# A change to a kernel

A Trainium2 kernel in raw Bass. Each change is traced through the code before it is run; then its result is given, and at the end why.

## The inputs

The reference program's inputs, by name, type and shape:

~~~text
L0_attn_x: float32 [8, 512, 256]
L0_attn_Wq: float32 [256, 256]
L0_attn_bq: float32 [256]
L0_attn_Wk: float32 [256, 256]
L0_attn_bk: float32 [256]
L0_attn_Wv: float32 [256, 256]
L0_attn_bv: float32 [256]
L0_attn_Wo: float32 [256, 256]
L0_attn_bo: float32 [256]
L0_attn_W1: float32 [256, 1024]
L0_attn_b1: float32 [1024]
L0_attn_W2: float32 [1024, 256]
L0_attn_b2: float32 [256]
L0_attn_ln1_w: float32 [256]
L0_attn_ln1_b: float32 [256]
L0_attn_ln2_w: float32 [256]
L0_attn_ln2_b: float32 [256]
L0_ffn_W_r: float32 [256, 256]
L0_ffn_W_k: float32 [256, 256]
L0_ffn_W_v: float32 [256, 256]
L0_ffn_mu_r: float32 [256]
L0_ffn_mu_k: float32 [256]
L0_c: float32 [8, 256]
L0_wmod: float32 [256, 1536]
~~~

## The kernel

This version passes the check below. Parts that the changes do not touch are left out, as marked.

~~~python
from contextlib import ExitStack
import concourse.bass as bass
from concourse import mybir
F32 = mybir.dt.float32
F32R = mybir.dt.float32r
BF16 = mybir.dt.bfloat16
F16 = mybir.dt.float16
I16 = mybir.dt.int16
ALU = mybir.AluOpType
ACT = mybir.ActivationFunctionType
AX = mybir.AxisListType
P = 128
EPS = 1e-5
DMA = 16
def hold(eng, sem, value):
    if value > 0:
        eng.wait_ge(sem, value)
class Banks:
    def __init__(self, banks):
        self.banks, self.free, self.at = banks, [], {}
    def take(self, key, sem, value):
        n, k = len(self.free), len(self.banks)
        self.at[key] = self.banks[n % k]
        self.free.append((sem, value))
        return self.at[key], self.free[n - k] if n >= k else (sem, 0)
def adaln_block(nc, x, w_attn, w_ff1, w_ff2, w_mix, w_mod, c_t, cols, bo, b2, out):
    B, L, D = x.shape
    NT = L // P
    KC = D // P
    FF = w_ff1.shape[1]
    MF = FF // P
    HD = 16
    HQ = 4
# ... lines 34 to 39 stand in the diff
    SR, MR = 96, 100
    NU, NG = 2 * B, 8 * B
    ctx = ExitStack()
    with ctx:
        def sb(name, shape, dt=F32):
            return ctx.enter_context(nc.sbuf_tensor(name, shape, dt))
        def sem(name):
            return ctx.enter_context(nc.semaphore(name))
        scratch = nc.dram_tensor("mod_rows", (B, 4, D), F32, kind="Internal").ap()
        bias_rows = nc.dram_tensor("bias_rows", (1, 2 * D), F32, kind="Internal").ap()
        wa_hi, wa_lo = sb("wa_hi", [P, KC, 3 * D], F32R), sb("wa_lo", [P, KC, 3 * D], F32R)
        wo = sb("wo", [P, KC, D])
        w1_hi, w1_lo = sb("w1_hi", [P, KC, FF], F32R), sb("w1_lo", [P, KC, FF], F32R)
# ... lines 53 to 59 stand in the diff
        bias_k = sb("bias_k", [P, 2, 2])
        bias_1 = sb("bias_1", [P, MF])
        cv = sb("cv", [P, KC])
        sct = sb("sct", [P, KC, B])
        mod_t = sb("mod_t", [P, B, 4])
        row_b = sb("row_b", [P, 2, D])
        m_t = sb("m_t", [64, P], F16)
        col_s, col_v = sb("col_s", [P, KC]), sb("col_v", [P, KC])
        peak, bound = sb("peak", [P, 3]), sb("bound", [P, 2])
        inv_s, scale_s = sb("inv_s", [P, 2]), sb("scale_s", [P, 3])
        bias_sq = sb("bias_sq", [P, 4])
        pick = sb("pick", [P, 2])
        xa = sb("xa", [P, NT, D])
        mod_a = sb("mod_a", [P, 2, D])
        h = [sb(f"h{i}", [P, NT, D]) for i in range(3)]
        cx = sb("cx", [P, NT, P])
        st_x, mv_x = sb("st_x", [P, NT, 6]), sb("mv_x", [P, NT, 2])
        st_h, mv_h = sb("st_h", [P, NT, 6]), sb("mv_h", [P, NT, 2])
        st_b, mv_b = sb("st_b", [P, 2, 6]), sb("mv_b", [P, 2, 2])
        st_c, mv_c = sb("st_c", [P, 2, 6]), sb("mv_c", [P, 2, 2])
        ve_x, rs_x = sb("ve_x", [P, NT]), sb("rs_x", [P, NT])
        ve_h, rs_h, nb_h = sb("ve_h", [P, NT]), sb("rs_h", [P, NT]), sb("nb_h", [P, NT])
        ve_b, rs_b, nb_b = sb("ve_b", [P, 2]), sb("rs_b", [P, 2]), sb("nb_b", [P, 2])
        ve_c, rs_c, nb_c = sb("ve_c", [P, 2]), sb("rs_c", [P, 2]), sb("nb_c", [P, 2])
        at_hi, at_lo = sb("at_hi", [P, KC, L], F32R), sb("at_lo", [P, KC, L], F32R)
        qt_hi, qt_lo = sb("qt_hi", [P, L], F16), sb("qt_lo", [P, L], F16)
        kt_hi, kt_lo = sb("kt_hi", [P, 2 * L], F16), sb("kt_lo", [P, 2 * L], F16)
        ct = sb("ct", [P, KC, L])
        q_st = sb("q_st", [P, 2, HQ, L], F16)
        k_st = sb("k_st", [P, 2, HQ, 2 * L], F16)
        vn = sb("vn", [P, NT, 4, HQ * VW], F16)
        v_blk = sb("v_blk", [P, 2, 8, 2, HQ * VW], F16)
        nmax = sb("nmax", [P, 2, HQ, NT])
        p32 = [sb(f"p32_{i}", [P, PW]) for i in range(2)]
        p_hi = [sb(f"p_hi{i}", [P, 7 * GW], F16) for i in range(2)]
        p_lo = [sb(f"p_lo{i}", [P, 7 * GW], F16) for i in range(2)]
        rsum = sb("rsum", [P, NT, 2])
        x1 = sb("x1", [P, NT, D])
        x2 = sb("x2", [P, NT, D])
        mod_g, mod_o = sb("mod_g", [P, D]), sb("mod_o", [P, D])
        nrm_b, nrm_c = sb("nrm_b", [P, 2, D]), sb("nrm_c", [P, 2, D])
        bt_hi, bt_lo = sb("bt_hi", [P, KC, 2 * P], F32R), sb("bt_lo", [P, KC, 2 * P], F32R)
        hid = sb("hid", [P, MF, 2 * P])
        h3 = sb("h3", [P, KC, 2 * P + 1])
        mixed = sb("mixed", [P, 3, KC, 2 * P])
        dif, xr, xk = mixed[:, 0, :, :], mixed[:, 1, :, :], mixed[:, 2, :, :]
# ... lines 106 to 112 stand in the diff
        x_t = x.rearrange("b (t p) c -> b p t c", p=P)
        out_t = out.rearrange("b (t p) c -> b p t c", p=P)
        s_x, s_moda = sem("x_in"), sem("moda_in")
        s_vin = [sem(f"v_in_{i}") for i in range(2)]
        s_stk = [sem(f"stacks_{j}") for j in range(HQ)]
        s_max = sem("max_in")
        s_xb = [sem(f"x2_in_{i}") for i in range(2)]
        s_modg, s_modo, s_out = sem("modg_in"), sem("modo_in"), sem("out_s")
        s_xst, s_xmv, s_xve, s_rsx, s_h1, s_h2 = (sem(n) for n in ("xst", "xmv", "xve", "rsx", "h1", "h2"))
        s_hst, s_hmv, s_hve, s_hrs, s_nbh, s_xa = (sem(n) for n in ("hst", "hmv", "hve", "hrs", "nbh", "xa_s"))
        s_tr1, s_ath, s_atl = sem("tr1"), sem("ath"), sem("atl")
        s_qk, s_qh, s_ql, s_kc, s_kh, s_kl = (sem(n) for n in ("qk", "qh", "ql", "kc_s", "kh", "kl"))
        s_v, s_v1, s_v3 = (sem(n) for n in ("v", "v1", "v3"))
        s_mxm, s_mov, s_mx, s_mtt, s_mt, s_ml = (sem(n) for n in ("mxm", "mov", "mx", "mtt", "mt", "ml"))
        s_st, s_ex, s_sel, s_ph, s_plv, s_plp = (sem(n) for n in ("st", "ex", "sel", "ph", "plv", "plp"))
        s_av, s_cs, s_cx, s_ctr, s_ct = (sem(n) for n in ("av", "cs", "cx_s", "ctr", "ct_s"))
        s_wo, s_x1 = sem("wo_s"), sem("x1_s")
        s_bst, s_bmv, s_bve, s_brs, s_nbb, s_n2 = (sem(n) for n in ("bst", "bmv", "bve", "brs", "nbb", "n2"))
        s_tr2, s_bth, s_btl, s_f1, s_gl = (sem(n) for n in ("tr2", "bth", "btl", "f1", "gl"))
        s_f2, s_y, s_yg, s_x2 = sem("f2"), sem("y"), sem("yg"), sem("x2_s")
        s_cst, s_cmv, s_cve, s_crs, s_nbc, s_n3 = (sem(n) for n in ("cst", "cmv", "cve", "crs", "nbc", "n3"))
        s_tr3, s_h3, s_zc, s_dif, s_xr, s_xk = (sem(n) for n in ("tr3", "h3_s", "zc", "dif_s", "xr_s", "xk_s"))
        s_rm, s_r, s_km, s_rl, s_ka, s_vb, s_o1, s_o2, s_o3 = (sem(n) for n in ("rm", "r", "km", "rl", "ka_s", "vb", "o1", "o2", "o3"))
        s_col, s_ctin, s_mod0, s_mod1, s_wa, s_wo_in, s_rows, s_w1, s_wb, s_w2 = (sem(n) for n in (
            "in_col", "in_ct", "in_mod0", "in_mod1", "in_wa", "in_wo", "in_rows", "in_w1", "in_wb", "in_w2"))
        s_top, s_gates, s_ones = sem("top_out"), sem("gates_out"), sem("ones_in")
        s_rout, s_rin, s_hb, s_b2 = sem("row_out"), sem("row_in"), sem("hb"), sem("b2_s")
        s_pool, s_sct, s_half, s_silu, s_modm, s_mtop = (sem(n) for n in ("pool0", "sct_s", "half_s", "silu", "modm", "mtop"))
        s_bm, s_bq, s_cv, s_ro, s_row, s_pick, s_bk = (sem(n) for n in ("bm", "bq_s", "cv_s", "ro", "row_s", "pick_s", "bk"))
        s_wah, s_wal, s_gm, s_cm, s_b1m, s_gate, s_modt, s_b1 = (sem(n) for n in (
# ... lines 143 to 149 stand in the diff
            if j in LOW_V:
                return s_plv, len(LOW_V) * u + LOW_V.index(j) + 1
            return s_plp, (4 - len(LOW_V)) * u + j - sum(v < j for v in LOW_V) + 1
        ct_in = cx[:, 0, 0:KC * B].rearrange("p (k b) -> p k b", k=KC)
        stage_a = mixed[:, :, :, :].rearrange("p o k n -> p (o k n)").rearrange("p (k n) -> p k n", k=KC)
        stage_1 = hid[:, :, :].rearrange("p m n -> p (m n)").rearrange("p (k n) -> p k n", k=KC)
        wmod_v = [t.rearrange("p (k a) c -> p k (a c)", k=KC) for t in (x1[:, :, :], w2[:, 0:4, :], w2[:, 4:8, :])]
        mod_row, mod_x = x2[0:B, :, :], [mod_g[0:B, :], mod_o[0:B, :]]
        rowf = tr[0:1, :]
        one_even, one_odd = k_st[0:16, 1, 0, 0:L], k_st[0:16, 1, 0, L:2 * L]
        squares, ones = ct[:, :, :], cx[:, 1, :]
        squares_v = kc[:, :].rearrange("p (k n) -> p k n", k=KC)
        pa, pm, pg, pc, pb, pr, pn, pv = psum[3], psum[7], psum[6], psum[7], psum[5], psum[4], psum[2], psum[5]
        def turns():
            for u in range(NU):
                yield u, u // 2, u % 2 == 0
        def batch(n):
            return 0 <= n < B
        def half_batch(i):
            return 0 <= i < NU
        block = ctx.enter_context(nc.Block())
        @block.tensor
        def _(e):
            def max_rows(u):
# ... lines 174 to 180 stand in the diff
                if not 0 <= u < NU:
                    return
                n, half = divmod(u, 2)
                for i in range(2):
                    c0 = i * D + half * P
                    bank, free = ring_s.take(("qk", u, i), *((s_ql, u + 1), (s_kc, u + 1))[i])
                    e.wait_ge(s_atl, 2 * (n + 1))
                    if u == 0:
                        e.wait_ge(s_wal, KC)
                    hold(e, *free)
                    for k in range(KC):
                        e.matmul(bank[:, :], wa_hi[:, k, c0:c0 + P], at_hi[:, k, :], start=(k == 0), stop=False)
                        e.matmul(bank[:, :], wa_hi[:, k, c0:c0 + P], at_lo[:, k, :], start=False, stop=False)
                        last = e.matmul(bank[:, :], wa_lo[:, k, c0:c0 + P], at_hi[:, k, :], start=False, stop=(k == KC - 1))
                    last.then_inc(s_qk, 1)
            def values(n, t2):
                if not batch(n):
                    return
                bank, free = ring_s.take(("v", n, t2), s_v3, 2 * n + t2 + 1)
                e.wait_ge(s_atl, 2 * (n + 1))
                if n == 0:
                    e.wait_ge(s_wvl, KC)
                hold(e, *free)
                for i in range(2):
                    ts = slice((2 * t2 + i) * P, (2 * t2 + i + 1) * P)
                    dst = bank[:, i * D:(i + 1) * D]
                    for k in range(KC):
                        e.matmul(dst, at_hi[:, k, ts], wa_hi[:, k, 2 * D:3 * D], start=(k == 0), stop=False)
                        e.matmul(dst, at_hi[:, k, ts], wa_lo[:, k, 2 * D:3 * D], start=False, stop=False)
                        last = e.matmul(dst, at_lo[:, k, ts], wa_hi[:, k, 2 * D:3 * D], start=False, stop=(k == KC - 1))
                last.then_inc(s_v, 1)
# ... lines 212 to 227 stand in the diff
                if n == 0:
                    e.wait_ge(s_pool, POOL_CONST)
                for k in range(KC):
                    bank, free = ring_s.take(("tr1", n, k), s_atl, 2 * n + k + 1)
                    e.wait_ge(s_xa, 4 * (n + 1))
                    hold(e, *free)
                    for t in range(NT):
                        last = e.transpose(bank[:, t * P:(t + 1) * P], xa[:, t, k * P:(k + 1) * P], ident[:, :])
                    last.then_inc(s_tr1, 1)
            def scores(gp, first, last_):
                if not 0 <= gp < NG:
                    return
                u, j = divmod(gp, 4)
                half = u % 2
                for i in range(first, last_):
                    bank, free = ring_s.take(("st", gp, i), s_ex, 4 * gp + i + 1)
                    if gp == 0 and i == 0:
                        e.wait_ge(s_ones, 4 * DMA)
                    if i == 0:
                        e.wait_ge(s_max, DMA * (u + 1))
                        e.wait_ge(s_stk[j], 6 * DMA * (u + 1))
                    hold(e, *free)
                    c0 = 0
                    for s in ((2 * i, 2 * i + 1) if i < 3 else (7, 6)):
                        w = min(QW, L - s * KW)
                        last = e.matmul(bank[:, c0:c0 + w], k_st[0:MR, half, j, s * P:(s + 1) * P],
# ... lines 254 to 256 left out
            def context(gp):
# ... lines 258 to 261 left out
                bank, free = ring_c.take(("av", gp), s_cx, gp + 1)
# ... lines 263 to 267 left out
                hold(e, *free)
                for t in range(NT):
                    dst = bank[:, t * 2 * VW:(t + 1) * 2 * VW].rearrange("p (a w) -> p a w", a=2)
                    pieces = [(p, s, c, v0) for p, v0 in ((p_hi[slot], 0), (p_lo[slot], HD))
                              for s, c in ((2 * t - 2, P), (2 * t - 1, KW), (2 * t, 0), (2 * t + 1, -KW)) if s >= 0]
                    for i, (p, s, c, v0) in enumerate(pieces):
                        c += {6: 6 * GW + KW, 7: 6 * GW}[s] if s > 5 else s * GW
                        last = e.matmul(dst[:, :, v0:VW], p[:, c:c + P], v_blk[:, half, s, :, j * VW + v0:(j + 1) * VW],
                                        start=(i == 0), stop=(i == len(pieces) - 1))
                last.then_inc(s_av, 1)
            def transposes_c(u):
                if not 0 <= u < NU:
                    return
                bank, free = ring_s.take(("ctr", u), s_ct, u + 1)
                e.wait_ge(s_cx, 4 * (u + 1))
                hold(e, *free)
                for t in range(NT):
                    last = e.transpose(bank[:, t * P:(t + 1) * P], cx[:, t, :], ident[:, :])
                last.then_inc(s_ctr, 1)
            def out_project(i):
# ... lines 288 to 290 left out
                bank, free = ring_s.take(("wo", i), s_x1, i + 1)
# ... lines 292 to 294 left out
                hold(e, *free)
                for t in range(2):
                    ts = slice((2 * t2 + t) * P, (2 * t2 + t + 1) * P)
                    dst = bank[:, t * D:(t + 1) * D]
                    for k in range(KC):
                        last = e.matmul(dst, ct[:, k, ts], wo[:, k, :], start=(k == 0), stop=(k == KC - 1))
                last.then_inc(s_wo, 1)
            def transposes_b(i):
                if not half_batch(i):
                    return
                bank, free = ring_b.take(("tr2", i), s_btl, i + 1)
                e.wait_ge(s_n2, 2 * (i + 1))
                hold(e, *free)
                for k in range(KC):
                    for t in range(2):
                        last = e.transpose(bank[:, (2 * k + t) * P:(2 * k + t + 1) * P], nrm_b[:, t, k * P:(k + 1) * P], ident[:, :])
                last.then_inc(s_tr2, 1)
            def up(i, first, last_):
                if not half_batch(i):
                    return
                for m2 in range(first, last_):
                    bank, free = ring_b.take(("f1", i, m2), s_gl, 8 * i + 2 * m2 + 2)
# ... lines 317 to 319 left out
                    hold(e, *free)
                    for m in (2 * m2, 2 * m2 + 1):
                        ms = slice(m * P, (m + 1) * P)
                        dst = bank[:, (m % 2) * 2 * P:(m % 2 + 1) * 2 * P]
                        for k in range(KC):
                            e.matmul(dst, w1_hi[:, k, ms], bt_hi[:, k, :], start=(k == 0), stop=False)
                            e.matmul(dst, w1_hi[:, k, ms], bt_lo[:, k, :], start=False, stop=False)
                            last = e.matmul(dst, w1_lo[:, k, ms], bt_hi[:, k, :], start=False, stop=(k == KC - 1))
                    last.then_inc(s_f1, 1)
            def down(i, t):
                if not half_batch(i):
                    return
                if t == 0:
                    bank, free = ring_f.take(("f2", i), s_y, i + 1)
                    e.wait_ge(s_gl, 8 * (i + 1))
                    e.wait_ge(s_w2, DMA)
                    hold(e, *free)
                dst = ring_f.at["f2", i][:, t * D:(t + 1) * D]
                for m in range(MF):
                    last = e.matmul(dst, hid[:, m, t * P:(t + 1) * P], w2[:, m, :], start=(m == 0), stop=(m == MF - 1))
                if t == 1:
                    last.then_inc(s_f2, 1)
            def transposes_d(i):
                if not half_batch(i):
                    return
                bank, free = ring_b.take(("tr3", i), s_h3, 2 * (i + 1))
                e.wait_ge(s_n3, 2 * (i + 1))
                hold(e, *free)
                for k in range(KC):
                    for t in range(2):
                        last = e.transpose(bank[:, (2 * k + t) * P:(2 * k + t + 1) * P], nrm_c[:, t, k * P:(k + 1) * P], ident[:, :])
                last.then_inc(s_tr3, 1)
            def receptance(i):
                if not half_batch(i):
                    return
                bank, free = ring_b.take(("r", i), s_r, i + 1)
                e.wait_ge(s_xr, 2 * (i + 1))
                e.wait_ge(s_wb, DMA)
                hold(e, *free)
                for t in range(2):
                    for k in range(KC):
                        last = e.matmul(bank[:, t * D:(t + 1) * D], xr[:, k, t * P:(t + 1) * P], wb[:, k, 0:D],
                                        start=(k == 0), stop=(k == KC - 1))
                last.then_inc(s_rm, 1)
            def keys(i):
                if not half_batch(i):
                    return
                bank, free = ring_b.take(("k", i), s_rl, i + 1)
                e.wait_ge(s_xk, 2 * (i + 1))
                hold(e, *free)
                for m in range(KC):
                    for k in range(KC):
                        last = e.matmul(bank[:, m * 2 * P:(m + 1) * 2 * P], wb[:, k, D + m * P:D + (m + 1) * P], xk[:, k, :],
                                        start=(k == 0), stop=(k == KC - 1))
                last.then_inc(s_km, 1)
            def values_b(i):
                if not half_batch(i):
                    return
                bank, free = ring_b.take(("vb", i), s_o1, i + 1)
                e.wait_ge(s_ka, i + 1)
                hold(e, *free)
                for t in range(2):
                    for k in range(KC):
                        last = e.matmul(bank[:, t * D:(t + 1) * D], ka[:, k, t * P:(t + 1) * P], wb[:, k, 2 * D:3 * D],
                                        start=(k == 0), stop=(k == KC - 1))
                last.then_inc(s_vb, 1)
            def setup_first():
                e.wait_ge(s_silu, 1)
                e.wait_ge(s_mod0, DMA)
                for k in range(KC):
                    last = e.matmul(pa[:, :], sct[:, k, 0:1].broadcast_to([P, P]), wmod_v[0][:, k, :], start=(k == 0), stop=(k == KC - 1))
# ... lines 391 to 405 left out
            def setup_peak():
                e.wait_ge(s_sq, 2 * KC)
                e.wait_ge(s_pool, 1)
# ... lines 409 to 420 left out
            def setup_mod_rest():
                e.wait_ge(s_mod1, 2 * DMA)
                e.wait_ge(s_silu, 1)
                for i, src in enumerate((wmod_v[1][:, :, 0:D], wmod_v[2][:, :, D:2 * D])):
# ... lines 425 to 428 left out
                for j, src in enumerate((wmod_v[1][:, :, D:2 * D], wmod_v[2][:, :, 0:D])):
# ... lines 430 to 449 left out
            maxima(0, 0)
            maxima(0, 1)
            values(0, 0)
            maxima(0, 2)
            values(0, 1)
            maxima(0, 3)
            project(1)
            max_rows(0)
            for b in range(B):
# ... lines 459 to 465 left out
                maxima(u + 1, 0)
# ... lines 467 to 475 left out
                maxima(u + 1, 1)
# ... lines 477 to 480 left out
                maxima(u + 1, 2)
# ... lines 482 to 486 left out
                maxima(u, 3)
# ... lines 488 to 499 left out
                maxima(u + 1, 0)
# ... lines 501 to 508 left out
                maxima(u + 1, 1)
# ... lines 510 to 516 left out
                maxima(u + 1, 2)
# ... lines 518 to 521 left out
                maxima(u + 1, 3)
# ... lines 523 to 563 left out
            values_b(NU - 2)
            transposes_d(NU - 1)
            keys(NU - 1)
            receptance(NU - 1)
            values_b(NU - 1)
        @block.scalar
        def _(e):
            def max_copy(u):
                if not 0 <= u < NU:
                    return
                e.wait_ge(s_mtt, u + 1)
                hold(e, s_max, DMA * u)
                e.activation(m_t[0:32, :], ring_s.at["mt", u][0:32, 0:P], ACT.Copy).then_inc(s_mt, 1)
            def max_send(u):
                if not 0 <= u < NU:
                    return
                e.wait_ge(s_ml, u + 1)
                hold(e, s_st, 16 * (u - 1))
                e.dma_start(q_st[SR:MR, u % 2, :, :], m_t[:, :]).then_inc(s_max, DMA)
            def high_qk(u):
                if not 0 <= u < NU:
                    return
                m = u % 2
# ... lines 587 to 593 stand in the diff
                e.wait_ge(s_qk, 2 * u + 2)
                for a in range(2):
                    e.activation(kt_hi[:, a:2 * L:2], ring_s.at["qk", u, 1][:, :], ACT.Identity, bias=bias_k[:, m, a:a + 1],
                                 scale=pick[:, a:a + 1]).then_inc(s_kh, 1)
                e.activation(kc[:, :], ring_s.at["qk", u, 1][:, :], ACT.Identity, bias=bias_q[:, 2 * m + 1:2 * m + 2]).then_inc(s_kc, 1)
            def split_v(n, t2):
                if not batch(n):
                    return
                if n == 0 and t2 == 0:
                    e.wait_ge(s_vones, 1)
                parts = vn[:, 2 * t2:2 * t2 + 2, :, :].rearrange("p t q (j w) -> p t (q j) w", w=VW)
                e.wait_ge(s_v, 2 * n + t2 + 1)
                hold(e, s_vin[0], 4 * DMA * n)
                hold(e, s_vin[1], 4 * DMA * n)
                e.activation(parts[:, :, :, HD:2 * HD], ring_s.at["v", n, t2][:, :].rearrange("p (t v d) -> p t v d", t=2, d=HD),
                             ACT.Copy).then_inc(s_v1, 1)
            def exps(gp, first, last_):
                if not 0 <= gp < NG:
                    return
                for i in range(first, last_):
                    w = 2 * QW if i < 3 else QW
                    e.wait_ge(s_st, 4 * gp + i + 1)
                    if i == 0 and gp >= 2:
# ... lines 617 to 619 left out
                    e.activation(p32[gp % 2][:, i * 2 * QW:i * 2 * QW + w], ring_s.at["st", gp, i][:, 0:w], ACT.Exp,
# ... lines 621 to 637 left out
            def high_a(n):
                if not batch(n):
                    return
                for k in range(KC):
# ... lines 642 to 644 left out
                    e.activation(at_hi[:, k, :], ring_s.at["tr1", n, k][:, :], ACT.Copy).then_inc(s_ath, 1)
            def context_t(u):
# ... lines 647 to 650 left out
                e.activation(ct[:, u % 2, :], ring_s.at["ctr", u][:, :], ACT.Copy).then_inc(s_ct, 1)
# ... lines 652 to 659 left out
            def high_b(i):
# ... lines 661 to 664 left out
                e.activation(bt_hi[:, :, :], ring_b.at["tr2", i][:, :].rearrange("p (k n) -> p k n", k=KC), ACT.Copy).then_inc(s_bth, 1)
            def gelu(i, first, last_):
                if not half_batch(i):
                    return
                for m in range(first, last_):
# ... lines 670 to 674 left out
                    e.activation(hid[:, m, :], ring_b.at["f1", i, m // 2][:, (m % 2) * 2 * P:(m % 2 + 1) * 2 * P],
# ... lines 676 to 684 left out
            def modulate(i):
# ... lines 686 to 691 left out
                for k in range(KC):
                    e.activation(h3[:, k, 1:2 * P + 1], ring_b.at["tr3", i][:, k * 2 * P:(k + 1) * 2 * P], ACT.Identity,
                                 bias=mod_t[:, n, k:k + 1], scale=mod_t[:, n, KC + k:KC + k + 1]).then_inc(s_h3, 1)
            def square(i):
# ... lines 696 to 698 left out
                e.activation(xk, ring_b.at["k", i][:, :].rearrange("p (k n) -> p k n", k=KC), ACT.Relu).then_inc(s_rl, 1)
                e.wait_ge(s_rl, i + 1)
                e.activation(ka, xk, ACT.Square).then_inc(s_ka, 1)
            def gate(i):
# ... lines 703 to 706 left out
                e.activation(tr[:, :], ring_b.at["r", i][:, :], ACT.Tanh, scale=0.5).then_inc(s_r, 1)
# ... lines 708 to 731 left out
            def load_ones():
                e.wait_ge(s_pool, POOL_ONES)
                for half in range(2):
                    for a, src in enumerate((one_even, one_odd)):
# ... lines 736 to 847 left out
        def _(e):
# ... lines 849 to 881 left out
            def low_a(n):
                if not batch(n):
                    return
                for k in range(KC):
                    e.wait_ge(s_ath, 2 * n + k + 1)
                    e.tensor_tensor(at_lo[:, k, :], ring_s.at["tr1", n, k][:, :], at_hi[:, k, :].bitcast(F32),
                                    ALU.subtract).then_inc(s_atl, 1)
            def low_qk(u):
                if not 0 <= u < NU:
                    return
                m = 2 * (u % 2)
                e.wait_ge(s_qh, u + 1)
                e.scalar_tensor_tensor(out=qt_lo[:, :], in0=ring_s.at["qk", u, 0][:, :], scalar=bias_q[:, m:m + 1],
                                       in1=qt_hi[:, :], op0=ALU.add, op1=ALU.subtract).then_inc(s_ql, 1)
                e.wait_ge(s_kc, u + 1)
                for a in range(2):
                    e.scalar_tensor_tensor(out=kt_lo[:, a:2 * L:2], in0=kc[:, :], scalar=pick[:, a:a + 1],
                                           in1=kt_hi[:, a:2 * L:2], op0=ALU.mult, op1=ALU.subtract).then_inc(s_kl, 1)
            def rest_v(n, t2):
                if not batch(n):
                    return
                parts = vn[:, 2 * t2:2 * t2 + 2, :, :].rearrange("p t q (j w) -> p t (q j) w", w=VW)
# ... lines 904 to 925 stand in the diff
                e.wait_ge(s_mt, u + 1)
                e.tensor_tensor(m_t[32:64, :], ring_s.at["mt", u][0:32, 0:P], m_t[0:32, :], ALU.subtract).then_inc(s_ml, 1)
            def low_p(gp):
                if not 0 <= gp < NG or gp % 4 not in LOW_V:
                    return
                e.wait_ge(s_ph, gp + 1)
                cut = lambda t: t[gp % 2][:, :].rearrange("p (n c) -> p n c", c=GW)[:, :, 0:QW]
                e.tensor_tensor(cut(p_lo), p32[gp % 2][:, :].rearrange("p (n c) -> p n c", c=QW), cut(p_hi),
                                ALU.subtract).then_inc(s_plv, 1)
            def normalise(gp):
                if not 0 <= gp < NG:
                    return
                u, j = divmod(gp, 4)
                bank = ring_c.at["av", gp][:, 0:8 * VW].rearrange("p (t a w) -> p t a w", t=NT, w=VW)
                csum = ring_c.at["av", gp][:, 8 * VW:8 * VW + NT * 2 * HD].rearrange("p (t a d) -> p t a d", t=NT, a=2)
                e.wait_ge(s_av, gp + 1)
                hold(e, s_cx, gp)
                e.reciprocal(rsum[:, :, :], bank[:, :, :, VW - 1])
                e.tensor_reduce(csum.rearrange("p t a d -> p (t a) d"),
                                ring_c.at["av", gp][:, 0:8 * VW].rearrange("p (v w) -> p v w", w=VW)[:, :, 0:2 * HD].rearrange(
                                    "p v (s d) -> p v d s", s=2), AX.X, ALU.add).then_inc(s_cs, 1)
                e.wait_ge(s_cs, gp + 1)
                hold(e, s_ctr, u)
                e.tensor_tensor(cx[:, :, :].rearrange("p t (a j d) -> p t a j d", a=2, d=HD)[:, :, :, j, :], csum,
                                rsum[:, :, :].rearrange("p t (a o) -> p t a o", o=1).broadcast_to([P, NT, 2, HD]),
                                ALU.mult).then_inc(s_cx, 1)
            def residual_a(i):
# ... lines 953 to 955 left out
                ts = slice(2 * t2, 2 * t2 + 2)
# ... lines 957 to 959 left out
                e.tensor_tensor(x1[:, ts, :], ring_s.at["wo", i][:, :].rearrange("p (t c) -> p t c", t=2), h[n % 3][:, ts, :],
# ... lines 961 to 966 left out
            def low_b(i):
# ... lines 968 to 970 left out
                e.tensor_tensor(bt_lo[:, :, :], ring_b.at["tr2", i][:, :].rearrange("p (k n) -> p k n", k=KC),
                                bt_hi[:, :, :].bitcast(F32), ALU.subtract).then_inc(s_btl, 1)
            def add_y(i):
                if not half_batch(i):
                    return
                ts = slice(2 * (i % 2), 2 * (i % 2) + 2)
                e.wait_ge(s_f2, i + 1)
                e.wait_ge(s_b2, i + 1)
                e.tensor_tensor(x1[:, ts, :], ring_f.at["f2", i][:, :].rearrange("p (t c) -> p t c", t=2), x1[:, ts, :],
                                ALU.add).then_inc(s_y, 1)
            def residual_b(i):
                if not half_batch(i):
                    return
                ts = slice(2 * (i % 2), 2 * (i % 2) + 2)
# ... lines 985 to 989 left out
            def mix(i):
# ... lines 991 to 995 left out
                for c_mu, dst, s_dst in ((c_mur, xr, s_xr), (c_muk, xk, s_xk)):
                    for k in range(KC):
                        e.scalar_tensor_tensor(out=dst[:, k, :], in0=dif[:, k, :], scalar=col[:, c_mu + k:c_mu + k + 1],
                                               in1=h3[:, k, 0:2 * P], op0=ALU.mult, op1=ALU.add).then_inc(s_dst, 1)
            def gated(i):
# ... lines 1001 to 1004 left out
                e.scalar_tensor_tensor(out=tr[:, :], in0=tr[:, :], scalar=1.0, in1=ring_b.at["vb", i][:, :],
                                       op0=ALU.add, op1=ALU.mult).then_inc(s_o1, 1)
            def output(i):
                if not half_batch(i):
                    return
                ts = slice(2 * (i % 2), 2 * (i % 2) + 2)
# ... lines 1011 to 1013 left out
            def setup_gates():
                e.wait_ge(s_gm, 1)
                n = 0
                for i, factor in enumerate((1.0, 0.5)):
                    src, row = pg[0:B, i * D:(i + 1) * D], mod_row[:, 2 + i, :]
                    hold(e, s_gate, 5 * i)
                    e.tensor_scalar(mod_x[0], src, 0.0, 2.0, ALU.is_ge, ALU.mult).then_inc(s_gate, 1)
# ... lines 1021 to 1044 left out
            def setup_peak():
                e.wait_ge(s_pn, 1)
                e.tensor_reduce(peak[:, 0:1], pn[:, :], AX.X, ALU.max).then_inc(s_peak, 1)
                e.tensor_reduce(peak[:, 1:2], pb[:, 8:12], AX.X, ALU.add).then_inc(s_peak, 1)
                e.tensor_reduce(peak[:, 2:3], pv[:, D:2 * D], AX.X, ALU.max).then_inc(s_peak, 1)
# ... lines 1050 to 1101 left out
            def setup_pick():
                e.wait_ge(s_pool, POOL_CONST - 1)
                e.tensor_reduce(pick[:, :], ident[:, :].rearrange("p (j a d) -> p a j d", a=2, d=HD), AX.XY, ALU.add).then_inc(s_pick, 1)
            def setup_ones():
                e.memset(vn[:, :, :, :], 1.0).then_inc(s_vones, 1)
            def setup_zeros():
                for t in (*p_hi, *p_lo):
                    last = e.memset(t[:, :], 0.0)
                last.then_inc(s_init, 1)
            setup_zeros()
            setup_pick()
            setup_silu()
            setup_ones()
            setup_first()
            stats_x(0)
            scale_x(0)
            shift_x(0)
            setup_attn()
            stats_h(0)
            setup_peak()
            setup_exp()
            setup_inv()
            low_a(0)
# ... lines 1125 to 1145 stand in the diff
                low_m(u)
                scale_x(b + 1)
                low_p(gp - 1)
                normalise(gp - 2)
# ... lines 1150 to 1157 stand in the diff
                stats_h(b + 1)
# ... lines 1159 to 1175 stand in the diff
                    setup_gates()
                    for k in range(KC):
                        e.wait_ge(s_w1h, k + 1)
                        e.scalar_tensor_tensor(out=w1_lo[:, k, :], in0=stage_1[:, k, :], scalar=col[:, c_ln2w + k:c_ln2w + k + 1],
                                               in1=w1_hi[:, k, :].bitcast(F32), op0=ALU.mult, op1=ALU.subtract).then_inc(s_w1l, 1)
                low_m(u + 1)
                low_p(gp + 3)
                normalise(gp + 2)
                low_qk(u + 2)
# ... lines 1185 to 1209 stand in the diff
            low_b(NU - 3)
            residual_b(NU - 4)
            normalise(NG - 2)
            gated(NU - 5)
            low_p(NG - 2)
            low_p(NG - 1)
            normalise(NG - 1)
            residual_a(NU - 2)
            stats_b(NU - 2)
            output(NU - 5)
            low_b(NU - 2)
            mix(NU - 4)
            add_y(NU - 3)
            residual_b(NU - 3)
            residual_a(NU - 1)
            stats_b(NU - 1)
            gated(NU - 4)
            output(NU - 4)
            mix(NU - 3)
            low_b(NU - 1)
            add_y(NU - 2)
            residual_b(NU - 2)
            gated(NU - 3)
# ... lines 1233 to 1242 left out
        def _(e):
# ... lines 1244 to 1283 left out
            def select(gp):
# ... lines 1285 to 1289 left out
                e.affine_select(out=tiles[:, :, 0:KW], in_=tiles[:, :, 0:KW], compare_op=ALU.is_ge, fill=0.0, base=1,
                                pattern=[[0, 7], [2, KW]], channel_multiplier=-1)
                c6 = 6 * QW + KW
                e.affine_select(out=p[:, c6:c6 + KW], in_=p[:, c6:c6 + KW], compare_op=ALU.is_ge, fill=0.0, base=1,
                                pattern=[[2, KW]], channel_multiplier=-1)
                e.affine_select(out=tiles[:, 0:6, 2 * KW:QW], in_=tiles[:, 0:6, 2 * KW:QW], compare_op=ALU.is_ge, fill=0.0, base=0,
                                pattern=[[0, 6], [-2, KW]], channel_multiplier=1).then_inc(s_sel, 1)
# ... lines 1297 to 1303 left out
            def bias_h(i):
# ... lines 1305 to 1307 left out
                rows = h[n % 3][:, 2 * t2:2 * t2 + 2, :]
                e.wait_ge(s_xa, 4 * (n + 1))
                e.wait_ge(s_rin, DMA)
                e.tensor_tensor(rows, rows, row_b[:, 0:1, :].broadcast_to([P, 2, D]), ALU.add).then_inc(s_hb, 1)
            def bias_x(i):
                if not half_batch(i):
                    return
                rows = x1[:, 2 * (i % 2):2 * (i % 2) + 2, :]
                e.wait_ge(s_n2, 2 * (i + 1))
                e.tensor_tensor(rows, rows, row_b[:, 1:2, :].broadcast_to([P, 2, D]), ALU.add).then_inc(s_b2, 1)
            def scale_y(i):
                if not half_batch(i):
                    return
                ts = slice(2 * (i % 2), 2 * (i % 2) + 2)
                e.wait_ge(s_y, i + 1)
                e.wait_ge(s_modg, DMA * (i // 2 + 1))
                e.tensor_tensor(x1[:, ts, :], x1[:, ts, :], mod_g[:, :].rearrange("p (o c) -> p o c", o=1).broadcast_to([P, 2, D]),
# ... lines 1325 to 1330 left out
                    e.memset(h3[:, :, 0:1], 0.0).then_inc(s_zc, 1)
                else:
                    e.wait_ge(s_h3, 2 * i)
                    e.tensor_copy(h3[:, :, 0:1], h3[:, :, 2 * P:2 * P + 1]).then_inc(s_zc, 1)
            def difference(i):
                if not half_batch(i):
                    return
                e.wait_ge(s_h3, 2 * (i + 1))
                hold(e, s_vb, i)
                e.tensor_tensor(dif, h3[:, :, 1:2 * P + 1], h3[:, :, 0:2 * P], ALU.subtract).then_inc(s_dif, 1)
            def scale_o(i):
                if not half_batch(i):
                    return
                rows = tr[:, :].rearrange("p (t c) -> p t c", t=2)
                e.wait_ge(s_o1, i + 1)
                e.wait_ge(s_modo, DMA * (i // 2 + 1))
                e.tensor_tensor(rows, rows, mod_o[:, :].rearrange("p (o c) -> p o c", o=1).broadcast_to([P, 2, D]),
                                ALU.mult).then_inc(s_o2, 1)
            def setup_inv():
                e.wait_ge(s_peak, 6)
                e.tensor_tensor(inv_s[:, :], bound[:, :], mhalf[:, 0:2], ALU.pow).then_inc(s_inv, 1)
            def setup_const():
# ... lines 1353 to 1365 stand in the diff
                e.memset(one_odd, 0.0).then_inc(s_pool, 1)
                e.wait_ge(s_pool, POOL_CONST + 2)
                e.memset(one_even[:, 0:L:2], -1.0).then_inc(s_pool, 1)
                e.memset(one_odd[:, 1:L:2], -1.0).then_inc(s_pool, 1)
            setup_const()
            setup_blocks()
            rstd_x(0)
            setup_ones()
            rstd_h(0)
            setup_inv()
            bias_h(0)
            for b in range(B):
                u, gp = 2 * b, 8 * b
                difference(u - 5)
                bias_h(u + 1)
                rstd_b(u - 3)
                select(gp - 2)
                low_p(gp - 2)
                scale_y(u - 4)
                rstd_x(b + 1)
                select(gp - 1)
                select(gp)
# ... lines 1388 to 1441 left out
        def _(e):
# ... lines 1443 to 1447 left out
            def load_mod_a(n):
# ... lines 1449 to 1452 left out
                e.dma_start(mod_a[:, :, :], scratch[n, 0:2, :].rearrange("(o r) c -> o r c", o=1).broadcast_to([P, 2, D])).then_inc(s_moda, DMA)
            def stacks(u):
# ... lines 1455 to 1461 left out
                for j in range(HQ):
                    src = slice(2 * HD * j, 2 * HD * (j + 1))
                    hold(e, s_st, 16 * (u - 2) + 4 * (j + 1))
                    for r, part in enumerate((qt_hi, qt_lo, qt_hi)):
                        e.dma_start(q_st[2 * HD * r:2 * HD * (r + 1), half, j, :], part[src, :]).then_inc(s_stk[j], DMA)
                    for r, part in enumerate((kt_hi, kt_hi, kt_lo)):
                        e.dma_start(k_st[2 * HD * r:2 * HD * (r + 1), half, j, :], part[src, :]).then_inc(s_stk[j], DMA)
# ... lines 1469 to 1476 left out
            def load_residual(i):
# ... lines 1478 to 1480 left out
                ts = slice(2 * t2, 2 * t2 + 2)
                hold(e, s_out, DMA * (i - 1))
                e.dma_start(x2[:, ts, :], x_t[n, :, ts, :]).then_inc(s_xb[i % 2], DMA)
            def load_mod_g(n):
# ... lines 1485 to 1488 left out
                e.dma_start(mod_g[:, :], scratch[n:n + 1, 2, :].broadcast_to([P, D])).then_inc(s_modg, DMA)
            def load_mod_o(n):
# ... lines 1491 to 1494 left out
                e.dma_start(mod_o[:, :], scratch[n:n + 1, 3, :].broadcast_to([P, D])).then_inc(s_modo, DMA)
            def store(i):
# ... lines 1497 to 1499 left out
                ts = slice(2 * t2, 2 * t2 + 2)
# ... lines 1501 to 1513 left out
            def rows_bias():
# ... lines 1515 to 1517 left out
                e.dma_start(row_b[:, :, :].rearrange("p r c -> p (r c)"), bias_rows.broadcast_to([P, 2 * D])).then_inc(s_rin, DMA)
# ... lines 1519 to 1599 left out
~~~

## The check

Each version is built for the chip and then run in the instruction-level simulator with its race detector on. The run must end, and the outputs must be finite and agree with the reference within bounds. A version can fail by a data race, a semaphore race, a deadlock, NaN or inf, wrong values, a read of memory that it has not written, or a refusal by the build. The simulator fills memory that was never written with NaN and refuses most reads of bytes that still belong to an earlier tile.

## Change 1, to the kernel above

~~~diff
--- before.py
+++ after.py
@@ -34,6 +34,8 @@
     VW = 2 * HD + 1
     SCALE = float(HD) ** -0.5
     KW = 64
+    QB = 32
+    WIN = P + QB
     QW = 3 * KW
     PW = 7 * QW
     GW = 4 * KW
@@ -53,7 +55,7 @@
         wb = sb("wb", [P, KC, 3 * D])
         w2 = sb("w2", [P, MF, D])
         ident = sb("ident", [P, P])
-        later = sb("later", [P, P - 1, 2], BF16)
+        later = sb("later", [P, 2 * (QB - 1)], BF16)
         mhalf = sb("mhalf", [P, NT])
         col = sb("col", [P, cols.shape[1]])
         bias_q = sb("bias_q", [P, 4])
@@ -106,7 +108,8 @@
         ka = dif
         tr = sb("tr", [P, 2 * D])
         kc = sb("kc", [P, L])
-        psum = [ctx.enter_context(nc.psum_tensor(f"bank{i}", [P, 512], F32)) for i in range(8)]
+        quad = ctx.enter_context(nc.psum_tensor("quad", [P, HQ, 512], F32))
+        psum = [quad[:, i, :] for i in range(HQ)] + [ctx.enter_context(nc.psum_tensor(f"bank{i}", [P, 512], F32)) for i in range(HQ, 8)]
         ring_s, ring_b = Banks(psum[0:4]), Banks(psum[6:8])
         ring_c, ring_f = Banks(psum[4:5]), Banks(psum[5:6])
         c_ln1w, c_ln1b, c_ln2w, c_ln2b, c_bq, c_bv, c_b1, c_mur, c_muk = 0, 2, 4, 6, 8, 12, 14, 22, 24
@@ -143,7 +146,7 @@
             "wah", "wal", "gm", "cm", "b1m", "gate", "modt", "b1_s"))
         s_wos, s_wvh, s_wvl, s_sq, s_bsq, s_pn, s_peak, s_inv, s_cs0, s_es = (sem(n) for n in ("wos", "wvh", "wvl", "sq", "bsq", "pn", "peak_s", "inv", "cs0", "es"))
         s_w1h, s_w1l, s_init, s_vones, s_first = (sem(n) for n in ("w1h", "w1l", "init", "vones", "first"))
-        POOL_CONST, POOL_ONES = 7, 11
+        POOL_CONST, POOL_ONES = 10, 14
         LOW_V = (0, 3)
         def low_of(gp):
             u, j = divmod(gp, 4)
@@ -174,7 +177,7 @@
                 if not 0 <= u < NU:
                     return
                 bank, free = ring_s.take(("mt", u), s_ml, u + 1)
-                e.wait_ge(s_mx, 16 * (u + 1))
+                e.wait_ge(s_mx, 4 * (u + 1))
                 hold(e, *free)
                 e.transpose(bank[0:32, 0:P], nmax[:, :, :, :].rearrange("p a j t -> p (a j t)"), ident[:, :]).then_inc(s_mtt, 1)
             def project(u):
@@ -212,16 +215,20 @@
             def maxima(u, qt):
                 if not 0 <= u < NU:
                     return
-                lo = max(qt - 1, 0) * P
-                w = (qt + 1) * P - lo
-                banks = [ring_s.take(("mx", u, qt, j), s_mx, 16 * u + HQ * qt + j + 1) for j in range(HQ)]
+                for j in range(HQ):
+                    hold(e, *ring_s.take(("mx", u, qt, j), s_mx, 4 * u + qt + 1)[1])
                 e.wait_ge(s_kh, 2 * (u + 1))
-                for bank, free in banks:
-                    hold(e, *free)
-                for j, (bank, free) in enumerate(banks):
-                    rows = slice(2 * HD * j, 2 * HD * (j + 1))
-                    e.matmul(bank[:, 0:2 * w], qt_hi[rows, qt * P:(qt + 1) * P], kt_hi[rows, 2 * lo:2 * (lo + w)],
-                             start=True, stop=True).then_inc(s_mxm, 1)
+                for qb in range(4):
+                    q0 = qt * P + qb * QB
+                    pad = max(P - q0, 0)
+                    for j in range(HQ):
+                        rows, dst = slice(2 * HD * j, 2 * HD * (j + 1)), quad[qb * QB:(qb + 1) * QB, j, :]
+                        if pad:
+                            e.matmul(dst[:, 0:2 * pad].rearrange("p (c a) -> p c a", a=2), qt_hi[rows, q0:q0 + QB],
+                                     kt_hi[rows, 0:2].rearrange("p (o a) -> p o a", o=1).broadcast_to([2 * HD, pad, 2]), start=True, stop=True)
+                        last = e.matmul(dst[:, 2 * pad:2 * WIN], qt_hi[rows, q0:q0 + QB], kt_hi[rows, 2 * (q0 - P + pad):2 * (q0 + QB)],
+                                        start=True, stop=True)
+                last.then_inc(s_mxm, 1)
             def transposes_a(n):
                 if not batch(n):
                     return
@@ -587,7 +594,7 @@
                 if u == 0:
                     e.wait_ge(s_bk, 2)
                 e.wait_ge(s_qk, 2 * u + 1)
-                hold(e, s_mxm, 16 * u)
+                hold(e, s_mxm, 4 * u)
                 for j in range(HQ):
                     hold(e, s_stk[j], 6 * DMA * u)
                 e.activation(qt_hi[:, :], ring_s.at["qk", u, 0][:, :], ACT.Identity, bias=bias_q[:, 2 * m:2 * m + 1]).then_inc(s_qh, 1)
@@ -904,22 +911,18 @@
                 e.wait_ge(s_v1, 2 * n + t2 + 1)
                 e.tensor_tensor(parts[:, :, :, 0:HD], ring_s.at["v", n, t2][:, :].rearrange("p (t v d) -> p t v d", t=2, d=HD),
                                 parts[:, :, :, HD:2 * HD], ALU.subtract).then_inc(s_v3, 1)
-            def maxima(u, qt, first, last_):
+            def maxima(u, qt):
                 if not 0 <= u < NU:
                     return
-                own = 0 if qt == 0 else P
                 if u == 0 and qt == 0:
                     e.wait_ge(s_pool, POOL_CONST - 1)
                 hold(e, s_mtt, u)
-                tile = lambda j: ring_s.at["mx", u, qt, j][:, :].rearrange("p (c a) -> p c a", a=2)
-                for j in range(first, last_):
-                    e.wait_ge(s_mxm, 16 * u + HQ * qt + j + 1)
-                    allowed = tile(j)[:, 0:P - 1, :] if own else tile(j)[:, 0:1, :].broadcast_to([P, P - 1, 2])
-                    e.copy_predicated(tile(j)[:, own + 1:own + P, :], later[:, :, :].bitcast(I16), allowed).then_inc(s_mov, 1)
-                for j in range(first, last_):
-                    e.wait_ge(s_mov, 16 * u + HQ * qt + j + 1)
-                    e.tensor_reduce(nmax[:, :, j, qt], tile(j)[:, max(own - 1, 0):own + P, :].rearrange("p c a -> p a c"),
-                                    AX.X, ALU.max).then_inc(s_mx, 1)
+                e.wait_ge(s_mxm, 4 * u + qt + 1)
+                e.copy_predicated(quad[:, :, 2 * P + 2:2 * WIN], later[:, :].rearrange("p (o c) -> p o c", o=1).broadcast_to([P, HQ, 2 * QB - 2]).bitcast(I16),
+                                  quad[:, :, 0:2 * QB - 2]).then_inc(s_mov, 1)
+                e.wait_ge(s_mov, 4 * u + qt + 1)
+                e.tensor_reduce(nmax[:, :, :, qt].rearrange("p a j -> p j a"),
+                                quad[:, :, 2 * QB - 2:2 * WIN].rearrange("p j (c a) -> p j a c", a=2), AX.X, ALU.max).then_inc(s_mx, 1)
             def low_m(u):
                 if not 0 <= u < NU:
                     return
@@ -1125,21 +1128,17 @@
             setup_wqk()
             low_qk(0)
             setup_wv()
-            maxima(0, 0, 0, 2)
-            maxima(0, 0, 2, 4)
+            maxima(0, 0)
             setup_mod()
-            maxima(0, 1, 0, 2)
             setup_rows()
-            maxima(0, 1, 2, 4)
+            maxima(0, 1)
             rest_v(0, 0)
-            maxima(0, 2, 0, 2)
             stats_x(1)
-            maxima(0, 2, 2, 4)
+            maxima(0, 2)
             rest_v(0, 1)
-            maxima(0, 3, 0, 2)
             for b in range(B):
                 u, gp = 2 * b, 8 * b
-                maxima(u, 3, 2, 4)
+                maxima(u, 3)
                 low_b(u - 3)
                 gated(u - 5)
                 low_p(gp - 2)
@@ -1150,8 +1149,7 @@
                 low_qk(u + 1)
                 residual_b(u - 4)
                 normalise(gp - 1)
-                maxima(u + 1, 0, 0, 2)
-                maxima(u + 1, 0, 2, 4)
+                maxima(u + 1, 0)
                 shift_x(b + 1)
                 output(u - 5)
                 low_p(gp)
@@ -1159,17 +1157,14 @@
                 residual_a(u - 2)
                 stats_b(u - 2)
                 low_p(gp + 1)
-                maxima(u + 1, 1, 0, 2)
-                maxima(u + 1, 1, 2, 4)
+                maxima(u + 1, 1)
                 low_p(gp + 2)
                 normalise(gp)
                 mix(u - 4)
-                maxima(u + 1, 2, 0, 2)
-                maxima(u + 1, 2, 2, 4)
+                maxima(u + 1, 2)
                 low_a(b + 1)
                 normalise(gp + 1)
-                maxima(u + 1, 3, 0, 2)
-                maxima(u + 1, 3, 2, 4)
+                maxima(u + 1, 3)
                 low_b(u - 2)
                 add_y(u - 3)
                 if u == 0:
@@ -1185,25 +1180,21 @@
                 gated(u - 4)
                 stats_x(b + 2)
                 normalise(gp + 3)
-                maxima(u + 2, 0, 0, 2)
                 output(u - 4)
-                maxima(u + 2, 0, 2, 4)
+                maxima(u + 2, 0)
                 residual_b(u - 3)
                 low_p(gp + 4)
                 residual_a(u - 1)
-                maxima(u + 2, 1, 0, 2)
-                maxima(u + 2, 1, 2, 4)
+                maxima(u + 2, 1)
                 normalise(gp + 4)
                 rest_v(b + 1, 0)
                 stats_b(u - 1)
                 mix(u - 3)
-                maxima(u + 2, 2, 0, 2)
                 u, gp = 2 * b + 1, 8 * b + 4
                 normalise(gp + 1)
-                maxima(u + 1, 2, 2, 4)
+                maxima(u + 1, 2)
                 rest_v(b + 1, 1)
                 add_y(u - 3)
-                maxima(u + 1, 3, 0, 2)
                 low_p(gp + 1)
                 if u == 1:
                     setup_bias()
@@ -1353,13 +1344,17 @@
                 e.memset(ones, 1.0).then_inc(s_pool, 1)
                 e.memset(mhalf[:, :], -0.5).then_inc(s_pool, 1)
                 e.memset(ident[:, :], 0.0).then_inc(s_pool, 1)
-                e.memset(later[:, :, :], 1.0).then_inc(s_pool, 1)
+                e.memset(later[:, :], 1.0).then_inc(s_pool, 1)
                 e.wait_ge(s_pool, 4)
                 e.affine_select(out=ident[:, :], in_=ident[:, :], compare_op=ALU.not_equal, fill=1.0, base=0,
                                 pattern=[[-1, P]], channel_multiplier=1).then_inc(s_pool, 1)
-                e.affine_select(out=later[:, :, :], in_=later[:, :, :], compare_op=ALU.is_ge, fill=0.0, base=0,
-                                pattern=[[1, P - 1], [0, 2]], channel_multiplier=-1).then_inc(s_pool, 1)
+                for qb in range(4):
+                    rows = slice(qb * QB, (qb + 1) * QB)
+                    e.wait_ge(s_pool, 5 + qb)
+                    e.affine_select(out=later[rows, :], in_=later[rows, :], compare_op=ALU.is_ge, fill=0.0, base=0,
+                                    pattern=[[1, QB - 1], [0, 2]], channel_multiplier=-1).then_inc(s_pool, 1)
             def setup_blocks():
+                e.wait_ge(s_pool, POOL_CONST - 1)
                 e.memset(v_blk[:, :, :, :, :], 0.0).then_inc(s_pool, 1)
             def setup_ones():
                 e.memset(one_even, 0.0).then_inc(s_pool, 1)
~~~

### Trace

1. The hunks in order:
   - Constants `QB = 32`, `WIN = 160`.
   - `later` shrinks to [P, 62] bf16.
   - PSUM banks 0-3 become one tensor `quad` [P, 4, 512], with `psum[0:4]` as views of it.
   - `POOL_CONST, POOL_ONES` go from 7, 11 to 10, 14.
   - `max_rows` waits for `4 * (u + 1)`.
   - Tensor `maxima` is rewritten over four query blocks, with one `s_mxm` increment per tile.
   - `high_qk` holds on `4 * u`.
   - Vector `maxima` becomes one `copy_predicated` and one `tensor_reduce` over four banks.
   - The vector schedule merges the split calls.
   - The pool constants use four `affine_select` calls, plus a wait in `setup_blocks`.

2. PSUM space. `quad` takes 4 × 2 KiB and the four other banks take 8 KiB, so all 16 KiB are used as before. `quad[:, j, :]` is 512 fp32, exactly one bank. `quad` is allocated first, so every j starts on a bank boundary. The space adds up.

3. Is `later` right? Per partition group the pattern is c - r >= 0 for c in 0..30, repeated for two parities, giving 62 values. Four calls on 32 rows give each block its own triangle, provided that `channel_multiplier` counts from the start partition of the call. With `base=0` in all four calls the code relies on this. Here `later[rows, :]` has one free dim of 62 while the pattern has dims 31 and 2; the element counts agree. The printed lines do not show whether the builder wants equal ranks. This stays as a residual risk.

4. Pool counts. The memsets reach 4 and the `ident` select reaches 5. The waits are 5, 6, 7, 8, with increments to 6, 7, 8, 9. `setup_blocks` waits for 9 and its memset makes 10 = `POOL_CONST`. The `setup_ones` memsets reach 12, the wait is `POOL_CONST + 2` = 12, and then 14 = `POOL_ONES`. Vector waits for `POOL_CONST - 1` = 9, which covers all four selects and `ident`. The chain is exact, and the extra wait, it seems, keeps the `v_blk` increment from standing in for a select.

5. Ring use. Does fixed bank j clash with the rotating ring? `ring_s.take` is called four times in `maxima`, so the four entries cover all four banks whatever the rotation, and each returned free condition is held. All previous users of banks 0-3 are therefore released before the first matmul. Later takers receive `(s_mx, 4u + qt + 1)`, which the single reduce signals after reading all banks. For u=0, qt=0 the earlier takes are tr1 twice and qk twice; these are released by `s_atl`, `s_ql` and `s_kc`. The question closes on the four holds.

6. Matmul shapes.
   - qt=0, qb=0: q0=0, pad=128. The pad matmul writes columns 0:256 from key 0. The main one writes 256:320 (64 columns) from `kt_hi` 0:64.
   - qt=0, qb=3: q0=96, pad=32. The pad covers 0:64 and the main 64:320 = 256 columns from 0:256.
   - qt=1, qb=0: pad 0, 320 columns from 0:320.
   - qt=3, qb=3: q0=480, source 704:1024 and 2L=1024, inside.

   Every partition block gets columns 0:320 for every j, so no unwritten byte is read. At most 320 columns stay within one bank.

7. Row tiles. Operand rows start at 32j and outputs at partition 32qb. The Trainium skill's PSUM page warns that different row tiles must not write one bank together. Bank j is only ever written by row tile j, and the four blocks of it lie in different quadrants, so the warning is met. The main matmul's `start=True` clears the bits of its bank and quadrant after the pad matmul; only bits are cleared, the pad data stay, and nothing accumulates onto them.

8. Is one increment on the last matmul enough? The Trainium skill's tensor engine page states that matmuls complete in program order and that a single increment on the last is sound. The count is 4u+qt+1 after tile qt. `high_qk(u)` holds on 4u, meaning that all four tiles of turn u-1 have read `qt_hi`. `max_rows` wants 4(u+1) reduces. All counts agree.

9. Mask semantics. Window column c is key q0-128+c. Row r must see keys up to column 128+r. The copy writes columns 129..159 (258:320) from columns 0..30 where c >= r. The reduce covers columns 31..159 (62:320, 129 per parity). Row r thus sees columns r..128+r, which is keys q-128..q. The old code, for row p, kept own columns up to p, previous-tile columns p..126, and column 127: the same set. For qt=0 the missing keys are key 0, as before (qb=3 column 31 is key -1, inside pad 32). The values agree.

10. Vector operands. `copy_predicated` has output [P, 4, 62], a mask broadcast to [P, 4, 62] in SBUF as int16, and data [P, 4, 62] in PSUM: a single PSUM tensor input and fp32 writes. Source and destination do not overlap (0:62 and 258:320). The reduce input is [P, 4, 2, 129] and its output `nmax[:, :, :, qt]` viewed as j, a is [P, 4, 2]. The advanced details page of the Trainium skill allows one instruction to read several PSUM banks. The reduce waits for `s_mov` 4u+qt+1, and `hold(e, s_mtt, u)` still protects `nmax`. Since every bank is held, no other engine is in those banks.

11. Deadlock by merging. Where two halves were adjacent, nothing moves. In the odd half, the first half of tile (u+1, 2) used to precede `normalise(gp + 1)`; now the whole tile follows it. Could Tensor need the early release of banks before it runs `context(gp + 1)`? That depends on whether a take from `ring_s` stands between `maxima(u + 1, 2)` and that context, and lines 510 to 516 and 518 to 521 are left out. The same holds for tile 3, now served at the next loop's head, with only `low_p(gp + 1)`, `setup_bias` and a few unprinted lines before it. In the prologue, tile 1 moves behind `setup_rows` and tile 2 behind `stats_x(1)`; neither is printed as needing `values(0, t2)`. No cycle follows from printed lines; the place is open.

12. Weighing. The ring, counts, window and mask all close. The riskiest new access is the four-bank vector operation on `quad` against the rotating ring, closed by `hold(e, *ring_s.take(...)[1])` for all four j. The remaining doubts are the delayed release around `normalise(gp + 1)` and, less so, the affine pattern's rank. A pass is the forecast.

Verdict before the run: it passes the check (chance of passing: 73 in 100).

### Result

The version passed the check.

## Why change 1 passed

A near version failed with a data race:

~~~text
RaceCondition: Serialization hazard (Pool instruction with Q7 core 2 reading SBUF partitions 32-47 then Pool instruction with Q7 core 0 reading SBUF partitions 32-47): the earlier instruction is Pool instruction #10 and engine Pool is only synchronized with Pool instructions through #8 when the current instruction issues; two Q7 cores both reading, or both writing, the same 16 SBUF partitions at the same time can corrupt data and hang the Pool engine (seen on trn2 hardware). Make the Pool engine wait for the earlier instruction's completion before it issues the current one.
Earlier instruction:
[cut]
~~~

From that version to this one:

~~~diff
--- before.py
+++ after.py
@@ -1351,7 +1351,9 @@
                 for qb in range(4):
                     rows = slice(qb * QB, (qb + 1) * QB)
+                    e.wait_ge(s_pool, 5 + qb)
                     e.affine_select(out=later[rows, :], in_=later[rows, :], compare_op=ALU.is_ge, fill=0.0, base=0,
                                     pattern=[[1, QB - 1], [0, 2]], channel_multiplier=-1).then_inc(s_pool, 1)
             def setup_blocks():
+                e.wait_ge(s_pool, POOL_CONST - 1)
                 e.memset(v_blk[:, :, :, :, :], 0.0).then_inc(s_pool, 1)
             def setup_ones():
~~~

The easiest place to break is the Pool setup. The old `later` select took all partitions, so both selects started at partition 0 and core k met the same 16 partitions in each. That equal start protected the passing kernel.

The new code runs `later[rows, :]` from partitions 0, 32, 64 and 96. Pool cores count from the operand's start, so in the `qb` = 1 call core 0 takes partitions 32-47. In the `ident` select, which starts at 0, core 2 takes them. The near version's message names exactly this: core 2 reading 32-47, then core 0 reading 32-47, with Pool synchronized only through #8. The pair is likely the `ident` select and the `qb` = 1 select, since the memsets read nothing and the `qb` = 0 call uses only cores 0 and 1.

`e.wait_ge(s_pool, 5 + qb)` closes it: 5 needs the `ident` select, and 6, 7 and 8 each need the previous block. `e.wait_ge(s_pool, POOL_CONST - 1)`, which is 9, keeps the `v_blk` memset behind the last select. There core 0 writes 96-111 and the memset's core 6 would write them too; without that wait alone: not run.

The rule comes from the message. The Trainium skill's GPSIMD page supports the need for a wait, because consecutive Pool instructions are no barrier between cores.

On a chip. No chip run of this version is shown, and a pass in the simulator leaves that open.

The trace in hindsight. Step 4 decided it by counting the waits 5 to 8 and 9 exactly, but its reason for the last, that it "keeps the `v_blk` increment from standing in for a select", is not what that wait does: it keeps the `v_blk` memset behind the last select. The core hazard was never named, and step 12 left it out of its risks. Step 7 is false in "Bank j is only ever written by row tile j": `project`, `values`, the transposes and `scores` also take banks 0-3 from `ring_s`, and the holds separate them. Within tensor `maxima` the statement is true. The result settles step 3's doubt on the pattern's rank, and step 11's on deadlock, for the simulator. Step 11 rested on left-out lines of the tensor block, as did step 5's list of earlier takes. Step 11 is false in "a few unprinted lines": in the vector block `setup_bias()` is line 1209, the last line of the diff's hunk there, and `low_b(NU - 3)` follows at once as line 1210, so the loop body has no unprinted line after it.

To carry over. When a full-height Pool instruction is split into calls at other start partitions, work out which core touches each 16 partitions in neighbouring Pool instructions, and check that a completion wait stands wherever the core differs.
